# A change to a kernel

A Trainium2 kernel in Tile for eight cores. Each change is traced through the code before it is run; then its result is given, and at the end why.

## The inputs

From the reference program:

~~~python
kernel_name = 'mk_flamingo_gated_d1_seqx_r4_b3d528'
~~~

The reference program's inputs, by name, type and shape, before any split over the cores:

~~~text
x: bfloat16 [4, 512, 256]
ctx_1024: bfloat16 [4, 512, 256]
g_xattn: bfloat16 [1]
g_ffn: bfloat16 [1]
L0_xattn_W_kv: bfloat16 [256, 512]
L0_xattn_W_q: bfloat16 [256, 256]
L0_xattn_W_proj: bfloat16 [256, 256]
L0_xattn_b_proj: bfloat16 [256]
L0_ffn_gate_w: bfloat16 [8, 256]
L0_ffn_w_up: bfloat16 [8, 768, 256]
L0_ffn_w_down: bfloat16 [8, 256, 384]
L0_ffn_sg_gate: bfloat16 [384, 256]
L0_ffn_sg_up: bfloat16 [384, 256]
L0_ffn_sg_down: bfloat16 [256, 384]
~~~

## The kernel

This version passes the check below.

~~~python
import concourse.bass as bass
from concourse import bass_isa, mybir
from concourse.masks import make_identity
BF = mybir.dt.bfloat16
F32 = mybir.dt.float32
ALU = mybir.AluOpType
ACT = mybir.ActivationFunctionType
EPS = 1e-5
SUM_LO = 1e-25
SUM_HI = 1e30
CORES = ("core_a", "core_b", "hbm")
def input_shard_spec():
    return {
        "x": (("core_a", "core_b"), "hbm", None),
        "ctx_1024": (("core_a", "core_b"), None, None),
        "L0_ffn_w_up": (CORES, None, None),
        "L0_ffn_w_down": (CORES, None, None),
    }
def kernel(tc, ins, outs):
    with (
        tc.sbuf_pool(name="const", bufs=1) as cp,
        tc.sbuf_pool(name="work", bufs=2) as wp,
        tc.psum_pool(name="ps_s", bufs=2) as ps_s,
        tc.psum_pool(name="ps_acc", bufs=2) as ps_acc,
        tc.psum_pool(name="ps_w", bufs=2) as ps_w,
        tc.manual_schedule(engines={mybir.EngineType.PE, mybir.EngineType.Activation, mybir.EngineType.DVE, mybir.EngineType.Pool}),
    ):
        body(tc, ins, outs, cp, wp, ps_s, ps_acc, ps_w)
def body(tc, ins, outs, cp, wp, ps_s, ps_acc, ps_w):
    nc = tc.nc
    V, G, A, T, S = nc.vector, nc.gpsimd, nc.scalar, nc.tensor, nc.sync
    out = outs[0]
    n = 128
    def load(eng, shape, src, name):
        t = cp.tile(shape, BF, name=name)
        eng.dma_start(out=t[:], in_=src)
        return t
    x_src = ins["x"][0].rearrange("(t p) d -> p t d", p=128)
    ctx_src = ins["ctx_1024"][0].rearrange("(t p) d -> p t d", p=128)
    kv_src = ins["L0_xattn_W_kv"][:].rearrange("(t p) d -> p t d", p=128)
    x_sb = cp.tile([128, 2, 256], BF, name="x_sb")
    ctx_sb = cp.tile([128, 4, 256], BF, name="ctx_sb")
    wkv = cp.tile([128, 2, 512], BF, name="wkv")
    S.dma_start(out=x_sb[:, 0], in_=x_src[:, 0])
    A.dma_start(out=ctx_sb[:, 0:2], in_=ctx_src[:, 0:2])
    S.dma_start(out=wkv[:, :, 0:256], in_=kv_src[:, :, 0:256])
    A.dma_start(out=ctx_sb[:, 2:4], in_=ctx_src[:, 2:4])
    wq = load(S, [128, 2, 256], ins["L0_xattn_W_q"][:].rearrange("(t p) d -> p t d", p=128), "wq")
    S.dma_start(out=wkv[:, :, 256:512], in_=kv_src[:, :, 256:512])
    S.dma_start(out=x_sb[:, 1], in_=x_src[:, 1])
    up_e = load(S, [128, 6, 256], ins["L0_ffn_w_up"][0].rearrange("(t p) d -> p t d", p=128), "up_e")
    dn_e = load(S, [128, 2, 384], ins["L0_ffn_w_down"][0].rearrange("(t p) f -> p t f", p=128), "dn_e")
    gate_s = load(S, [128, 3, 256], ins["L0_ffn_sg_gate"][:].rearrange("(t p) d -> p t d", p=128), "gate_s")
    up_s = load(S, [128, 3, 256], ins["L0_ffn_sg_up"][:].rearrange("(t p) d -> p t d", p=128), "up_s")
    dn_s = load(S, [128, 2, 384], ins["L0_ffn_sg_down"][:].rearrange("(t p) f -> p t f", p=128), "dn_s")
    wp_sb = load(S, [128, 2, 256], ins["L0_xattn_W_proj"][:].rearrange("(t p) d -> p t d", p=128), "wp_sb")
    bp = load(S, [128, 256], ins["L0_xattn_b_proj"][:].partition_broadcast(128), "bp")
    xb = cp.tile([128, 2, 256], F32, name="xb")
    gw = cp.tile([128, 256], BF, name="gw")
    G.memset(gw[:], 0.0)
    S.dma_start(out=gw[0:8], in_=ins["L0_ffn_gate_w"][:])
    gg = cp.tile([128, 2], BF, name="gg")
    S.dma_start(out=gg[:, 0:1], in_=ins["g_xattn"][:].partition_broadcast(128))
    S.dma_start(out=gg[:, 1:2], in_=ins["g_ffn"][:].partition_broadcast(128))
    ident = cp.tile([128, 128], BF, name="ident")
    make_identity(nc, ident[:])
    nhalf = cp.tile([128, 2], F32, name="nhalf")
    G.memset(nhalf[:], -0.5)
    warm = cp.tile([128, 2], F32, name="warm")
    A.activation(out=warm[:], in_=nhalf[:], func=ACT.Exp)
    mask = cp.tile([128, 8], F32, name="mask")
    G.memset(mask[:], 1.0)
    G.affine_select(out=mask[:], in_=mask[:], compare_op=ALU.is_ge, fill=0.0, base=0, pattern=[[-16, 8]], channel_multiplier=1)
    G.affine_select(out=mask[:], in_=mask[:], compare_op=ALU.is_ge, fill=0.0, base=15, pattern=[[16, 8]], channel_multiplier=-1)
    maskb = cp.tile([128, 8], BF, name="maskb")
    G.tensor_copy(maskb[:], mask[:])
    zer = cp.tile([128, 512], BF, name="zer")
    V.memset(zer[:], 0.0)
    Vp = cp.tile([128, 4, 16, 32], BF, name="Vp")
    sf = cp.tile([128, 4, 512], F32, name="sf")
    pr = cp.tile([128, 4, 512], BF, name="pr")
    mx2 = cp.tile([128, 2, 512], F32, name="mx2")
    oT = cp.tile([128, 128], BF, name="oT")
    onesb = cp.tile([128, 128], BF, name="onesb")
    G.memset(onesb[:], 1.0)
    Va = cp.tile([128, 4, 16, 17], BF, name="Va")
    G.memset(Va[:, :, :, 16:17], 1.0)
    th = cp.tile([128, 2], F32, name="th")
    def rstd_of(mv, k):
        rs = wp.tile([128, 2], F32, name="rs")
        V.tensor_scalar(rs[:, 0:k], mv[:, 0:k, 1], EPS, None, ALU.add)
        G.tensor_tensor(rs[:, 0:k], rs[:, 0:k], nhalf[:, 0:k], ALU.pow)
        return rs
    xn = cp.tile([128, 2, 256], BF, name="xn")
    ln = {}
    def ln1a(t):
        st = wp.tile([128, 1, 6], F32, name="st")
        mv = wp.tile([128, 1, 2], F32, name="mv")
        V.bn_stats(st[:, 0], x_sb[:, t])
        V.bn_aggr(mv[:, 0], st[:, 0])
        ln[t] = mv, rstd_of(mv, 1)
    def ln1b(t):
        mv, rs1 = ln[t]
        V.tensor_scalar(xn[:, t], x_sb[:, t], mv[:, 0, 0:1], rs1[:, 0:1], ALU.subtract, ALU.mult)
    ctxT = cp.tile([128, 2, 512], BF, name="ctxT")
    def ctrans(kh):
        pt = ps_s.tile([128, 2, 2, 128], BF, name="pt", tag="s")
        for k in range(2):
            for c in range(2):
                T.transpose(pt[:, c, k], ctx_sb[:, 2 * kh + k, c * 128 : (c + 1) * 128], ident[:])
        A.copy(ctxT[:, :, kh * 256 : (kh + 1) * 256], pt[:].rearrange("p c k q -> p c (k q)"))
    xnT = cp.tile([128, 2, 256], BF, name="xnT")
    KT = cp.tile([128, 2, 512], BF, name="KT")
    QT = cp.tile([128, 2, 256], BF, name="QT")
    QTm = cp.tile([128, 2, 8, 256], BF, name="QTm")
    def kproj(g, lo, hi, eng):
        pk = ps_w.tile([128, 512], F32, name="pk", tag="w")
        for c in range(2):
            T.matmul(pk[:, lo:hi], lhsT=wkv[:, c, g * 128 : (g + 1) * 128], rhs=ctxT[:, c, lo:hi], start=c == 0, stop=c == 1)
        (A.copy if eng is A else V.tensor_copy)(KT[:, g, lo:hi], pk[:, lo:hi])
    def xtrans(t):
        pt = ps_w.tile([128, 2, 128], BF, name="pt", tag="w")
        for c in range(2):
            T.transpose(pt[:, c], xn[:, t, c * 128 : (c + 1) * 128], ident[:])
        V.tensor_copy(xnT[:, :, t * n : (t + 1) * n], pt[:])
    def qproj(g):
        pq = ps_acc.tile([128, n], F32, name="pq", tag="acc")
        for c in range(2):
            T.matmul(pq[:], lhsT=wq[:, c, g * 128 : (g + 1) * 128], rhs=xnT[:, c, 0:n], start=c == 0, stop=c == 1)
        return pq
    def qproj1():
        pq = ps_w.tile([128, 2, n], F32, name="pq1", tag="w")
        for g in range(2):
            for c in range(2):
                T.matmul(pq[:, g], lhsT=wq[:, c, g * 128 : (g + 1) * 128], rhs=xnT[:, c, n:], start=c == 0, stop=c == 1)
        V.tensor_copy(QT[:, :, n:], pq[:])
    def qmask(g, t, hq, eng, src=None):
        sl = slice(t * n, (t + 1) * n)
        src = QT[:, g, sl] if src is None else src[:]
        hs = slice(4 * hq, 4 * hq + 4)
        eng.tensor_tensor(QTm[:, g, hs, sl], src.unsqueeze(1).to_broadcast([128, 4, n]), maskb[:, hs].unsqueeze(2).to_broadcast([128, 4, n]), ALU.mult)
    def vproj(kk):
        pv = ps_w.tile([128, 2, 256], F32, name="pv", tag="w")
        for j in range(2):
            k = 2 * kk + j
            for c in range(2):
                T.matmul(pv[:, j], lhsT=ctxT[:, c, k * 128 : (k + 1) * 128], rhs=wkv[:, c, 256:512], start=c == 0, stop=c == 1)
        V.tensor_copy(Va[:, 2 * kk : 2 * kk + 2, :, 0:16], pv[:].rearrange("p j (h d) -> p j h d", d=16))
    pes = {}
    Os = [None, None]
    def sunit(ti, u, go=True):
        q, kh = divmod(u, 2)
        g, hq = divmod(q, 2)
        s = ps_s.tile([128, 2, 4, n], F32, name="s", tag="s")
        for j in range(2):
            k = 2 * kh + j
            T.matmul(s[:, j], lhsT=KT[:, g, k * 128 : (k + 1) * 128], rhs=QTm[:, g, 4 * hq : 4 * hq + 4, ti * n : (ti + 1) * n], start=True, stop=True)
        pes[ti, u] = s
        if go:
            eunit(ti, u)
    def eunit(ti, u):
        s = pes[ti, u]
        pe = wp.tile([128, 2, 4, n], BF, name="pe", bufs=8)
        A.activation(out=pe[:], in_=s[:], func=ACT.Exp, scale=0.25)
        pes[ti, u] = pe
    def pvunit(ti, q):
        if q == 0:
            Os[ti] = ps_acc.tile([128, 16, 17], F32, name="O", tag="acc")
        for hh in range(4):
            h = 4 * q + hh
            for k in range(4):
                T.matmul(Os[ti][:, h], lhsT=pes[ti, 2 * q + k // 2][:, k % 2, hh], rhs=Va[:, k, h], start=k == 0, stop=k == 3)
    mine = [cp.tile([128, 768], BF, name=f"mine{k}") for k in range(3)]
    wall = [cp.tile([128, 8, 768], BF, name=f"wall{k}") for k in range(3)]
    wsh = cp.tile([128, 3, 768], BF, name="wsh")
    ofin = [cp.tile([128, 256], BF, name=f"ofin{k}") for k in range(2)]
    oall = [cp.tile([128, 8, 256], BF, name=f"oall{k}") for k in range(2)]
    PIECES = [(0, 0, 128)] + [(1, lo, lo + 32) for lo in (0, 32, 64, 96)]
    gT = cp.tile([128, 2, 8], BF, name="gT")
    def wpiece(dst, gate, up, dn, ft, evac=True):
        pw = ps_w.tile([128, 6, 128], BF, name="pw", tag="w")
        for gu, src in ((0, gate), (1, up)):
            for c in range(2):
                T.transpose(pw[:, 2 * gu + c], src[:, ft, c * 128 : (c + 1) * 128], ident[:])
        for c in range(2):
            T.transpose(pw[:, 4 + c], dn[:, c, ft * 128 : (ft + 1) * 128], ident[:])
        if evac:
            V.tensor_copy(dst, pw[:].rearrange("p a b -> p (a b)"))
        return pw
    with tc.collective(
        replica_groups=[list(range(8))],
        shared_outs=[w[:] for w in wall] + [oall[k][lo:hi] for k, lo, hi in PIECES],
        sems=8,
    ) as cc:
        def own(ft):
            wpiece(mine[ft][:], up_e[:, 0:3], up_e[:, 3:6], dn_e, ft)
            inc = cc.remote_dma_broadcast_einops(wall[ft][:], mine[ft][:], remote_sem=cc.sems[ft], repeat="R p f -> S p R f")
            cc.wait_inc(cc.sems[ft], inc, acquire=[wall[ft][:]])
        def shared(ft, evac=True):
            return wpiece(wsh[:, ft], gate_s, up_s, dn_s, ft, evac)
        def shared_evac(ft, pw):
            V.tensor_copy(wsh[:, ft], pw[:].rearrange("p a b -> p (a b)"))
        def gates():
            pg = ps_w.tile([128, 2, 128], BF, name="pg", tag="w")
            for c in range(2):
                T.transpose(pg[:, c], gw[:, c * 128 : (c + 1) * 128], ident[:])
            V.tensor_copy(gT[:], pg[:, :, 0:8])
        x1s = [cp.tile([128, 256], F32, name=f"x1_{k}") for k in range(2)]
        xTs = [cp.tile([128, 2, n], BF, name=f"xT_{k}") for k in range(2)]
        xcs = [cp.tile([128, 8, 2, n], BF, name=f"xc_{k}") for k in range(2)]
        combs = [cp.tile([128, 8], BF, name=f"comb_{k}") for k in range(2)]
        tmp = {}
        def check(ti):
            sums = Os[ti][:, :, 16]
            cl = wp.tile([128, 16], F32, name="cl")
            V.tensor_scalar(cl[:], sums, SUM_LO, SUM_HI, ALU.max, ALU.min)
            bad = wp.tile([128, 16], BF, name="bad")
            V.tensor_tensor(bad[:], cl[:], sums, ALU.not_equal)
            tmp["bad", ti] = bad
        def flag(ti):
            pn = ps_w.tile([128, 16], F32, name="pn", tag="w")
            T.matmul(pn[:], lhsT=onesb[:], rhs=tmp["bad", ti][:], start=True, stop=True)
            fl = wp.tile([1, 1], mybir.dt.int32, name="fl")
            V.tensor_reduce(fl[:], pn[0:1, :], axis=mybir.AxisListType.X, op=ALU.max)
            tmp["fl", ti] = fl
        def guard(ti):
            reg = nc.values_load(tmp["fl", ti][0:1, 0:1], engines=[mybir.EngineType.PE, mybir.EngineType.Activation, mybir.EngineType.DVE, mybir.EngineType.Pool])
            with tc.If(reg != 0):
                exact(ti, tmp[ti])
        def exact(ti, On):
            ps = ps_w.tile([128, 512], F32, name="ps", tag="w")
            V.memset(Vp[:], 0.0)
            V.tensor_copy(Vp[:, :, :, 0:17], Va[:])
            for q in range(4):
                g, hq = divmod(q, 2)
                for k in range(4):
                    T.matmul(ps[:], lhsT=KT[:, g, k * 128 : (k + 1) * 128], rhs=QTm[:, g, 4 * hq : 4 * hq + 4, ti * n : (ti + 1) * n], start=True, stop=True)
                    V.tensor_copy(sf[:, k], ps[:])
                V.tensor_tensor(mx2[:], sf[:, 0:2], sf[:, 2:4], ALU.max)
                V.tensor_tensor(mx2[:, 0], mx2[:, 0], mx2[:, 1], ALU.max)
                G.partition_all_reduce(mx2[:, 1], mx2[:, 0], 128, bass_isa.ReduceOp.max)
                V.tensor_tensor(sf[:], sf[:], mx2[:, 1].unsqueeze(1).to_broadcast([128, 4, 512]), ALU.subtract)
                A.activation(out=sf[:], in_=sf[:], func=ACT.Tanh, scale=0.125)
                V.tensor_scalar(sf[:], sf[:], -1.0, 1.0, ALU.mult, ALU.add)
                V.reciprocal(sf[:], sf[:])
                V.tensor_scalar(pr[:], sf[:], 2.0, -1.0, ALU.mult, ALU.add)
                for k in range(4):
                    T.matmul(ps[:], lhsT=Vp[:, k, 4 * q : 4 * q + 4], rhs=pr[:, k], start=k == 0, stop=k == 3)
                for h in range(4):
                    V.tensor_copy(oT[32 * h : 32 * h + 32], ps[32 * h : 32 * h + 32, h * n : (h + 1) * n])
                pt = ps[:, 0:128].rearrange("p (h d) -> p h d", d=32)
                T.matmul(ps[:, 0:128], lhsT=oT[:], rhs=ident[:], start=True, stop=True)
                rx = wp.tile([128, 4, 1], F32, name="rx")
                V.reciprocal(rx[:], pt[:, :, 16:17])
                V.tensor_tensor(On[:, q * 64 : (q + 1) * 64].rearrange("p (h d) -> p h d", d=16), pt[:, :, 0:16], rx[:].to_broadcast([n, 4, 16]), ALU.mult)
        def mid1r(ti):
            rec = wp.tile([128, 16, 1], F32, name="rec")
            V.reciprocal(rec[:], Os[ti][:, :, 16:17])
            tmp[ti] = rec
        def mid1(ti):
            O = Os[ti]
            rec = tmp[ti]
            On = wp.tile([128, 256], BF, name="On")
            V.tensor_tensor(On[:].rearrange("p (h d) -> p h d", d=16), O[:, :, 0:16], rec[:].to_broadcast([n, 16, 16]), ALU.mult)
            tmp[ti] = On
        def copyT(ti, dst, src):
            (V.tensor_copy if ti == 0 else A.copy)(dst, src)
        def mid1b(ti):
            pt = ps_w.tile([128, 2, 128], BF, name="pt2", tag="w")
            for c in range(2):
                T.transpose(pt[:, c], tmp[ti][:, c * 128 : (c + 1) * 128], ident[:])
            OnT = wp.tile([128, 2, n], BF, name="OnT")
            copyT(ti, OnT[:], pt[:])
            tmp[ti] = OnT
        def mid2(ti):
            pp = ps_w.tile([128, 256], F32, name="pp", tag="w")
            for c in range(2):
                T.matmul(pp[:], lhsT=tmp[ti][:, c], rhs=wp_sb[:, c], start=c == 0, stop=c == 1)
            x1 = x1s[ti]
            V.scalar_tensor_tensor(x1[:], pp[:], th[:, 0:1], xb[:, ti], ALU.mult, ALU.add)
        def mid2s(ti):
            x1 = x1s[ti]
            st2 = wp.tile([128, 1, 6], F32, name="st2")
            mv2 = wp.tile([128, 1, 2], F32, name="mv2")
            V.bn_stats(st2[:, 0], x1[:])
            V.bn_aggr(mv2[:, 0], st2[:, 0])
            rs2 = rstd_of(mv2, 1)
            tmp[ti] = mv2, rs2
        def mid2b(ti):
            mv2, rs2 = tmp[ti]
            x1 = x1s[ti]
            xn2 = wp.tile([128, 256], BF, name="xn2")
            V.tensor_scalar(xn2[:], x1[:], mv2[:, 0, 0:1], rs2[:, 0:1], ALU.subtract, ALU.mult)
            tmp[ti] = xn2
        def mid3(ti):
            pt = ps_w.tile([128, 2, 128], BF, name="pt3", tag="w")
            for c in range(2):
                T.transpose(pt[:, c], tmp[ti][:, c * 128 : (c + 1) * 128], ident[:])
            V.tensor_copy(xTs[ti][:], pt[:])
        def mid4(ti):
            pl = ps_w.tile([128, 8], F32, name="pl", tag="w")
            for c in range(2):
                T.matmul(pl[:], lhsT=xTs[ti][:, c], rhs=gT[:, c], start=c == 0, stop=c == 1)
            m8 = wp.tile([128, 8], F32, name="m8")
            V.max(m8[:], pl[:])
            nb = wp.tile([128, 1], F32, name="nb")
            V.tensor_scalar(nb[:], m8[:, 0:1], m8[:, 1:2], -0.5, ALU.add, ALU.mult)
            sel = wp.tile([128, 8], F32, name="sel")
            V.tensor_scalar(sel[:], pl[:], m8[:, 1:2], 0.5, ALU.is_ge, ALU.mult)
            sg = wp.tile([128, 8], F32, name="sg")
            A.activation(out=sg[:], in_=pl[:], func=ACT.Tanh, bias=nb[:])
            tmp[ti] = sg, sel
        def mid4b(ti):
            sg, sel = tmp[ti]
            V.scalar_tensor_tensor(combs[ti][:], sg[:], 1.0, sel[:], ALU.add, ALU.mult)
        def mid5(ti, hf, mult=True):
            pc = ps_w.tile([128, 4, n], F32, name="pc", tag="w")
            for q in range(4):
                e = 4 * hf + q
                T.matmul(pc[:, q], lhsT=combs[ti][:, e : e + 1].to_broadcast([n, 128]), rhs=ident[:], start=True, stop=True)
            tmp["pc", ti, hf] = pc
            if not mult:
                return
            for k in range(2):
                mid5k(ti, hf, k)
        def mid5k(ti, hf, ep):
            pc = tmp["pc", ti, hf]
            V.tensor_tensor(
                xcs[ti][:, 4 * hf + 2 * ep : 4 * hf + 2 * ep + 2],
                pc[:, 2 * ep : 2 * ep + 2].unsqueeze(2).to_broadcast([128, 2, 2, n]),
                xTs[ti][:].unsqueeze(1).to_broadcast([128, 2, 2, n]),
                ALU.mult,
            )
        order = [(8, f) for f in range(3)] + [(e, f) for lo in (0, 4) for f in range(3) for e in range(lo, lo + 4)]
        Ys = [None, None]
        hhs = {}
        done = [0, 0]
        def W(e, f):
            return wsh[:, f] if e == 8 else wall[f][:, e]
        def gu_mm(ti, us, big):
            ug = g_mm(ti, us, big)
            u_mm(ti, ug)
            return ug
        def g_mm(ti, us, big=True):
            m = 4 if big else 2
            gu = (ps_s if big else ps_w).tile([128, 2, m, n], F32, name="gu", tag="s" if big else "w")
            for ui, (e, f) in enumerate(us):
                w = W(e, f)
                for k in range(2):
                    T.matmul(gu[:, 0, ui], lhsT=w[:, k * 128 : (k + 1) * 128], rhs=xTs[ti][:, k], start=k == 0, stop=k == 1)
            return us, gu
        def u_mm(ti, ug):
            us, gu = ug
            for ui, (e, f) in enumerate(us):
                w = W(e, f)
                for k in range(2):
                    r = xTs[ti][:, k] if e == 8 else xcs[ti][:, e, k]
                    T.matmul(gu[:, 1, ui], lhsT=w[:, 256 + k * 128 : 256 + (k + 1) * 128], rhs=r, start=k == 0, stop=k == 1)
        def silu(ug):
            us, gu = ug
            nu = len(us)
            h1 = wp.tile([128, 4, n], F32, name="h1", bufs=3)
            A.activation(out=h1[:, :nu], in_=gu[:, 0, :nu], func=ACT.Silu)
            return us, gu, h1
        def mul(ug):
            us, gu, h1 = ug
            nu = len(us)
            hh = wp.tile([128, 4, n], BF, name="hh", bufs=4)
            V.tensor_tensor(hh[:, :nu], h1[:, :nu], gu[:, 1, :nu], ALU.mult)
            return us, hh
        def silu_t(ug):
            us, gu = ug
            nu = len(us)
            tt = wp.tile([128, 4, n], F32, name="tt")
            A.activation(out=tt[:, :nu], in_=gu[:, 0, :nu], func=ACT.Tanh, scale=0.5)
            return us, gu, tt
        def mul_t(ug):
            us, gu, tt = ug
            nu = len(us)
            hh = wp.tile([128, 4, n], BF, name="hh", bufs=4)
            h1 = wp.tile([128, 4, n], F32, name="h1", bufs=3)
            V.scalar_tensor_tensor(h1[:, :nu], tt[:, :nu], 1.0, gu[:, 0, :nu], ALU.add, ALU.mult)
            V.scalar_tensor_tensor(hh[:, :nu], h1[:, :nu], 0.5, gu[:, 1, :nu], ALU.mult, ALU.mult)
            return us, hh
        def y_unit(ti, uh):
            us, hh = uh
            if Ys[ti] is None:
                Ys[ti] = ps_acc.tile([128, 256], F32, name="Y", tag="acc")
            for ui, (e, f) in enumerate(us):
                T.matmul(Ys[ti][:], lhsT=hh[:, ui], rhs=W(e, f)[:, 512:768], start=done[ti] == 0, stop=done[ti] == 26)
                done[ti] += 1
        def fin(ti):
            V.scalar_tensor_tensor(ofin[ti][:], Ys[ti][:], th[:, 1:2], x1s[ti][:], ALU.mult, ALU.add)
            dst = out.rearrange("b (h t) d -> t (b h) d", h=2)
            for j, (k, lo, hi) in enumerate(PIECES):
                if k == ti:
                    inc = cc.remote_dma_broadcast_einops(oall[k][lo:hi], ofin[k][lo:hi], remote_sem=cc.sems[3 + j], repeat="R p f -> S p R f")
                    cc.wait_inc(cc.sems[3 + j], inc, acquire=[oall[k][lo:hi]])
                    S.dma_start(out=dst[k * n + lo : k * n + hi], in_=oall[k][lo:hi])
        def spin(k):
            dm = ps_acc.tile([128, 512], F32, name="dm", tag="acc")
            for _ in range(k):
                T.matmul(dm[:], lhsT=zer[:, 0:128], rhs=zer[:], start=True, stop=True)
        spin(6)
        ln1a(0)
        ln1b(0)
        ctrans(0)
        ctrans(1)
        xtrans(0)
        kproj(0, 0, 256, A)
        pq = qproj(0)
        kproj(0, 256, 512, A)
        qmask(0, 0, 0, V, pq)
        pq1 = qproj(1)
        V.tensor_copy(QT[:, 1, 0:n], pq1[:])
        sunit(0, 0)
        qmask(0, 0, 1, V, pq)
        sunit(0, 1)
        ln1a(1)
        kproj(1, 0, 512, V)
        ln1b(1)
        qmask(1, 0, 0, G)
        qmask(1, 0, 1, G)
        sunit(0, 2)
        vproj(0)
        sunit(0, 3)
        vproj(1)
        xtrans(1)
        sunit(0, 4)
        sunit(0, 5)
        own(0)
        pvunit(0, 0)
        qproj1()
        sunit(0, 6)
        for g in range(2):
            for hq in range(2):
                qmask(g, 1, hq, V if g + hq == 0 else G)
        pvunit(0, 1)
        own(1)
        sunit(0, 7)
        A.activation(out=th[:], in_=gg[:], func=ACT.Tanh)
        for t in range(2):
            G.tensor_scalar(xb[:, t], bp[:], th[:, 0:1], None, ALU.mult)
            G.tensor_tensor(xb[:, t], xb[:, t], x_sb[:, t], ALU.add)
        gates()
        own(2)
        sunit(1, 0)
        pvunit(0, 2)
        sunit(1, 1)
        pvunit(0, 3)
        check(0)
        mid1r(0)
        sunit(1, 2)
        flag(0)
        mid1(0)
        p0 = shared(0, False)
        guard(0)
        mid1b(0)
        shared_evac(0, p0)
        sunit(1, 3)
        mid2(0)
        mid2s(0)
        pvunit(1, 0)
        sunit(1, 4)
        shared(1)
        sunit(1, 5)
        pvunit(1, 1)
        sunit(1, 6)
        mid2b(0)
        mid3(0)
        p2 = shared(2, False)
        mid4(0)
        shared_evac(2, p2)
        sunit(1, 7)
        pvunit(1, 2)
        mid4b(0)
        u0 = g_mm(0, order[0:3])
        mid5(0, 0)
        u_mm(0, u0)
        u0 = silu(u0)
        groups = [order[i : i + 4] for i in range(3, 27, 4)]
        g = g_mm(0, groups[0])
        pvunit(1, 3)
        u_mm(0, g)
        g = silu(g)
        u0 = mul(u0)
        h0 = mul(g)
        mid5(0, 1, False)
        g1 = silu(gu_mm(0, groups[1], True))
        y_unit(0, u0)
        check(1)
        mid1r(1)
        flag(1)
        mid1(1)
        y_unit(0, h0)
        g2 = silu(gu_mm(0, groups[2], True))
        guard(1)
        mid1b(1)
        h1 = mul(g1)
        mid5k(0, 1, 0)
        mid5k(0, 1, 1)
        y_unit(0, h1)
        g3 = silu(gu_mm(0, groups[3], True))
        h2 = mul(g2)
        mid2(1)
        h3 = mul(g3)
        mid2s(1)
        y_unit(0, h2)
        g4 = silu(gu_mm(0, groups[4], True))
        y_unit(0, h3)
        h4 = mul(g4)
        mid2b(1)
        g5 = silu(gu_mm(0, groups[5], True))
        mid3(1)
        y_unit(0, h4)
        mid4(1)
        groups = [order[0:3]] + [order[i : i + 4] for i in range(3, 23, 4)]
        a = silu(gu_mm(1, groups[0], True))
        mid4b(1)
        prev = mul(g5)
        mid5(1, 0)
        b = g_mm(1, groups[1])
        y_unit(0, prev)
        u_mm(1, b)
        b = silu(b)
        a = mul(a)
        fin(0)
        b = mul(b)
        c = g_mm(1, groups[2])
        y_unit(1, a)
        u_mm(1, c)
        c = mul(silu(c))
        mid5(1, 1, False)
        mid5k(1, 1, 0)
        mid5k(1, 1, 1)
        y_unit(1, b)
        d = gu_mm(1, groups[3], True)
        d = mul(silu(d))
        y_unit(1, c)
        prev = d
        for us in groups[4:]:
            cur = mul(silu(gu_mm(1, us, True)))
            y_unit(1, prev)
            prev = cur
        e0 = mul(silu(gu_mm(1, order[23:25], False)))
        e1 = mul(silu(gu_mm(1, order[25:27], False)))
        y_unit(1, prev)
        y_unit(1, e0)
        y_unit(1, e1)
        fin(1)
~~~

## The check

Each version is built for the chip and then run in the instruction-level simulator with its race detector on. The run must end, and the outputs must be finite and agree with the reference within bounds. A version can fail by a data race, a semaphore race, a deadlock, NaN or inf, wrong values, a read of memory that it has not written, or a refusal by the build. The simulator fills memory that was never written with NaN and refuses most reads of bytes that still belong to an earlier tile. Tile gives a tile its slot at its first write; tiles of one tag take their slots in the order in which the code first writes them, while other ready work may be reordered; a deadlock over slots is found when the kernel is built.

## Change 1, to the kernel above

~~~diff
--- before.py
+++ after.py
@@ -86,6 +86,7 @@
     Va = cp.tile([128, 4, 16, 17], BF, name="Va")
     G.memset(Va[:, :, :, 16:17], 1.0)
     th = cp.tile([128, 2], F32, name="th")
+    hth = cp.tile([128, 1], F32, name="hth")
     def rstd_of(mv, k):
         rs = wp.tile([128, 2], F32, name="rs")
         V.tensor_scalar(rs[:, 0:k], mv[:, 0:k, 1], EPS, None, ALU.add)
@@ -207,8 +208,8 @@
             V.tensor_copy(gT[:], pg[:, :, 0:8])
         x1s = [cp.tile([128, 256], F32, name=f"x1_{k}") for k in range(2)]
         xTs = [cp.tile([128, 2, n], BF, name=f"xT_{k}") for k in range(2)]
-        xcs = [cp.tile([128, 8, 2, n], BF, name=f"xc_{k}") for k in range(2)]
-        combs = [cp.tile([128, 8], BF, name=f"comb_{k}") for k in range(2)]
+        accs = [cp.tile([128, 256], F32, name=f"acc_{k}") for k in range(2)]
+        combs = [cp.tile([128, 8], F32, name=f"comb_{k}") for k in range(2)]
         tmp = {}
         def check(ti):
             sums = Os[ti][:, :, 16]
@@ -306,35 +307,16 @@
             nb = wp.tile([128, 1], F32, name="nb")
             V.tensor_scalar(nb[:], m8[:, 0:1], m8[:, 1:2], -0.5, ALU.add, ALU.mult)
             sel = wp.tile([128, 8], F32, name="sel")
-            V.tensor_scalar(sel[:], pl[:], m8[:, 1:2], 0.5, ALU.is_ge, ALU.mult)
+            V.tensor_scalar(sel[:], pl[:], m8[:, 1:2], hth[:], ALU.is_ge, ALU.mult)
             sg = wp.tile([128, 8], F32, name="sg")
             A.activation(out=sg[:], in_=pl[:], func=ACT.Tanh, bias=nb[:])
             tmp[ti] = sg, sel
         def mid4b(ti):
             sg, sel = tmp[ti]
             V.scalar_tensor_tensor(combs[ti][:], sg[:], 1.0, sel[:], ALU.add, ALU.mult)
-        def mid5(ti, hf, mult=True):
-            pc = ps_w.tile([128, 4, n], F32, name="pc", tag="w")
-            for q in range(4):
-                e = 4 * hf + q
-                T.matmul(pc[:, q], lhsT=combs[ti][:, e : e + 1].to_broadcast([n, 128]), rhs=ident[:], start=True, stop=True)
-            tmp["pc", ti, hf] = pc
-            if not mult:
-                return
-            for k in range(2):
-                mid5k(ti, hf, k)
-        def mid5k(ti, hf, ep):
-            pc = tmp["pc", ti, hf]
-            V.tensor_tensor(
-                xcs[ti][:, 4 * hf + 2 * ep : 4 * hf + 2 * ep + 2],
-                pc[:, 2 * ep : 2 * ep + 2].unsqueeze(2).to_broadcast([128, 2, 2, n]),
-                xTs[ti][:].unsqueeze(1).to_broadcast([128, 2, 2, n]),
-                ALU.mult,
-            )
-        order = [(8, f) for f in range(3)] + [(e, f) for lo in (0, 4) for f in range(3) for e in range(lo, lo + 4)]
-        Ys = [None, None]
-        hhs = {}
-        done = [0, 0]
+        order = [(8, f) for f in range(3)] + [(e, f) for e in range(8) for f in range(3)]
+        Ys = {}
+        pend = []
         def W(e, f):
             return wsh[:, f] if e == 8 else wall[f][:, e]
         def gu_mm(ti, us, big):
@@ -354,7 +336,7 @@
             for ui, (e, f) in enumerate(us):
                 w = W(e, f)
                 for k in range(2):
-                    r = xTs[ti][:, k] if e == 8 else xcs[ti][:, e, k]
+                    r = xTs[ti][:, k]
                     T.matmul(gu[:, 1, ui], lhsT=w[:, 256 + k * 128 : 256 + (k + 1) * 128], rhs=r, start=k == 0, stop=k == 1)
         def silu(ug):
             us, gu = ug
@@ -384,13 +366,19 @@
             return us, hh
         def y_unit(ti, uh):
             us, hh = uh
-            if Ys[ti] is None:
-                Ys[ti] = ps_acc.tile([128, 256], F32, name="Y", tag="acc")
             for ui, (e, f) in enumerate(us):
-                T.matmul(Ys[ti][:], lhsT=hh[:, ui], rhs=W(e, f)[:, 512:768], start=done[ti] == 0, stop=done[ti] == 26)
-                done[ti] += 1
+                if f == 0:
+                    Ys[ti, e] = ps_acc.tile([128, 256], F32, name="Y", tag="acc")
+                T.matmul(Ys[ti, e][:], lhsT=hh[:, ui], rhs=W(e, f)[:, 512:768], start=f == 0, stop=f == 2)
+                if f == 2:
+                    pend.append((ti, e))
+        def flush():
+            while pend:
+                ti, e = pend.pop(0)
+                base, w = (x1s[ti], th[:, 1:2]) if e == 8 else (accs[ti], combs[ti][:, e : e + 1])
+                dst = ofin[ti] if e == 7 else accs[ti]
+                V.scalar_tensor_tensor(dst[:], Ys[ti, e][:], w, base[:], ALU.mult, ALU.add)
         def fin(ti):
-            V.scalar_tensor_tensor(ofin[ti][:], Ys[ti][:], th[:, 1:2], x1s[ti][:], ALU.mult, ALU.add)
             dst = out.rearrange("b (h t) d -> t (b h) d", h=2)
             for j, (k, lo, hi) in enumerate(PIECES):
                 if k == ti:
@@ -439,6 +427,7 @@
         own(1)
         sunit(0, 7)
         A.activation(out=th[:], in_=gg[:], func=ACT.Tanh)
+        G.tensor_scalar(hth[:], th[:, 1:2], 0.5, None, ALU.mult)
         for t in range(2):
             G.tensor_scalar(xb[:, t], bp[:], th[:, 0:1], None, ALU.mult)
             G.tensor_tensor(xb[:, t], xb[:, t], x_sb[:, t], ALU.add)
@@ -474,77 +463,63 @@
         sunit(1, 7)
         pvunit(1, 2)
         mid4b(0)
-        u0 = g_mm(0, order[0:3])
-        mid5(0, 0)
-        u_mm(0, u0)
-        u0 = silu(u0)
+        u0 = silu_t(gu_mm(0, order[0:3], True))
         groups = [order[i : i + 4] for i in range(3, 27, 4)]
-        g = g_mm(0, groups[0])
         pvunit(1, 3)
-        u_mm(0, g)
-        g = silu(g)
-        u0 = mul(u0)
-        h0 = mul(g)
-        mid5(0, 1, False)
-        g1 = silu(gu_mm(0, groups[1], True))
-        y_unit(0, u0)
+        g0 = silu(gu_mm(0, groups[0], True))
+        u0 = mul_t(u0)
         check(1)
         mid1r(1)
+        mid1(1)
+        g1 = silu(gu_mm(0, groups[1], True))
         flag(1)
-        mid1(1)
+        y_unit(0, u0)
+        h0 = mul(g0)
+        flush()
         y_unit(0, h0)
         g2 = silu(gu_mm(0, groups[2], True))
         guard(1)
         mid1b(1)
+        flush()
         h1 = mul(g1)
-        mid5k(0, 1, 0)
-        mid5k(0, 1, 1)
         y_unit(0, h1)
         g3 = silu(gu_mm(0, groups[3], True))
         h2 = mul(g2)
+        flush()
         mid2(1)
+        y_unit(0, h2)
         h3 = mul(g3)
         mid2s(1)
-        y_unit(0, h2)
+        flush()
         g4 = silu(gu_mm(0, groups[4], True))
         y_unit(0, h3)
         h4 = mul(g4)
+        flush()
         mid2b(1)
         g5 = silu(gu_mm(0, groups[5], True))
         mid3(1)
         y_unit(0, h4)
         mid4(1)
-        groups = [order[0:3]] + [order[i : i + 4] for i in range(3, 23, 4)]
-        a = silu(gu_mm(1, groups[0], True))
+        h5 = mul(g5)
+        flush()
+        a = silu(gu_mm(1, order[0:3], True))
         mid4b(1)
-        prev = mul(g5)
-        mid5(1, 0)
-        b = g_mm(1, groups[1])
-        y_unit(0, prev)
-        u_mm(1, b)
-        b = silu(b)
-        a = mul(a)
+        y_unit(0, h5)
+        prev = mul(a)
+        flush()
         fin(0)
-        b = mul(b)
-        c = g_mm(1, groups[2])
-        y_unit(1, a)
-        u_mm(1, c)
-        c = mul(silu(c))
-        mid5(1, 1, False)
-        mid5k(1, 1, 0)
-        mid5k(1, 1, 1)
-        y_unit(1, b)
-        d = gu_mm(1, groups[3], True)
-        d = mul(silu(d))
-        y_unit(1, c)
-        prev = d
-        for us in groups[4:]:
+        for us in groups[:5]:
             cur = mul(silu(gu_mm(1, us, True)))
+            flush()
             y_unit(1, prev)
             prev = cur
         e0 = mul(silu(gu_mm(1, order[23:25], False)))
+        flush()
         e1 = mul(silu(gu_mm(1, order[25:27], False)))
         y_unit(1, prev)
+        flush()
         y_unit(1, e0)
+        flush()
         y_unit(1, e1)
+        flush()
         fin(1)
~~~

### Trace

1. Hunks in order.
 - New `hth` tile, [128,1] F32, in the const pool.
 - `xcs` (8 x 2 x 128 BF16 = 4096 B, twice) removed. `accs` (1024 B, twice) added. `combs` becomes F32.
 - `mid4`: the constant 0.5 becomes the pointer scalar `hth[:]`.
 - `mid5`, `mid5k` and their `ps_w` tiles removed. `order` becomes expert-major. `Ys` becomes a dict, `pend` a list, `done` goes.
 - `u_mm`: the moving operand is always `xTs[ti][:, k]`.
 - `y_unit`: one `acc` PSUM tile per (ti, e), with start at f == 0 and stop at f == 2. `flush` is new. `fin` loses its arithmetic.
 - A Pool write of `hth` after `th`.
 - The tail schedule is rewritten. `silu_t` and `mul_t` are used for the first group, and `mid1(1)` comes before `flag(1)`.

2. Is `hth` written before it is read, and is it legal? `G.tensor_scalar(hth[:], th[:, 1:2], 0.5, None, ALU.mult)` follows the Tanh that writes all of `th`. Both tiles are SBUF, so Pool may touch them. `mid4(0)` comes far later, and the tile dependency orders DVE behind Pool. In `V.tensor_scalar(sel[:], pl[:], m8[:, 1:2], hth[:], ...)` both pointers are F32. The Trainium skill's Vector page requires two [P,1] scalars to share a dtype, and they do. The only tensor input is `pl` in PSUM.

3. Does the arithmetic still give the reference value? Before, the gate weight multiplied the up-projection input, and `fin` multiplied the sum by `th[:, 1:2]`. The up path enters the product linearly, so the weight can move to the output. Now `combs` = (tanh + 1) * is_ge * 0.5 * th1, the old weight times th1. `Ys` has tokens on partitions, since `lhsT=hh[:, ui]` is [ff, token], and `combs[ti][:, e:e+1]` is one value per token. The shared expert uses `th[:, 1:2]` with base `x1s`, so the residual enters once. Experts 0 to 6 add into `accs`, and expert 7 writes `ofin`. Expert 8 comes first in `order`, so `accs` is written before its first read. The F32 weight loses less precision than the BF16 one did. The values agree.

4. Does `flush` use legal operands? `in0` is PSUM, `in1` SBUF and the scalar SBUF F32, so there is one PSUM tensor input. In-place `accs` is the same address element by element in F32, with no shifted overlap. The output is F32 or BF16 in SBUF. These are legal.

5. Is the PSUM accumulation right? Each Y is [128,256] F32, 1024 B padded to its own bank. Within an expert f runs 0, 1, 2: start clears the bank's bits, then two adds follow. Groups crossing a `y_unit` boundary, such as (1,0) in h0 and (1,1), (1,2) in h1, have no other start in that bank between them, because the other live Y holds the other slot. A new start in a bank needs the old tile released.

6. Do two `acc` slots suffice, given that PE runs in code order? The `acc` tiles open in this order: dm, pq, pq1, O0, O1, Y(0,8), Y(0,0), and so on. Y(0,8) needs O0 free, and its last reader is `mid1(0)`. Y(0,0) needs O1 free: `check(1)`, `mid1r(1)` and `mid1(1)` are all emitted before `y_unit(0, h0)`, and `exact` reads no `Os`.
 - h0 = (0,0),(0,1),(0,2),(1,0): Y(0,1) needs Y(0,8) drained, and `flush()` stands just before.
 - h1 = (1,1),(1,2),(2,0),(2,1): Y2 needs Y0, flushed after `mid1b(1)`.
 - h2 = (2,2),(3,0..2): Y3 needs Y1, flushed before `mid2(1)`.
 - h3 = (4,0..2),(5,0): needs Y2 and Y3, flushed after `mid2s(1)`.
 - h4 = (5,1),(5,2),(6,0),(6,1): Y6 needs Y4, flushed after `h4 = mul(g4)`.
 - h5 = (6,2),(7,0..2): Y7 needs Y5, flushed after `h5 = mul(g5)`.

 For the first tile the drains always come earlier.

7. Same for ti = 1. `flush()` before `fin(0)` drains Y6 and Y7, so `ofin[0]` is complete. Trip 1 writes Y(1,8). Trip 2 flushes it, then writes Y0 and Y1. Trip 3: flush Y0, then Y2. Trip 4: flush Y1, then Y3. Trip 5: flush Y2 and Y3, then Y4 and Y5. After e0 a flush takes Y4, and `prev` (19:23) opens Y6. A flush takes Y5, and e0 = (6,2),(7,0) opens Y7. A flush takes Y6, e1 = (7,1),(7,2) closes Y7, and the last flush writes `ofin[1]` before `fin(1)`. All 27 units are covered, and no slot cycle appears.

8. Do the `ps_s` slots hang? u0 and g0 take the slots of s(1,6) and s(1,7), freed by their Exp. g1 needs u0, whose last reader `mul_t` is emitted before. g2 needs g0 (`h0 = mul(g0)`), g3 needs g1, g4 needs g2, g5 needs g3, a needs g4, and the loop's first trip needs g5 (`h5`). Every multiply precedes the allocation waiting on it. e0 and e1 use `ps_w`, each one 2 KiB bank, and nothing from `mid5` holds that tag any longer.

9. Work buffers. `hh` has four: h3 needs u0's consumed, done by `y_unit(0, u0)`; h4 needs h0's, h5 needs h1's, and `mul(a)` needs h2's, all consumed earlier. At the end prev, e0 and e1 are three live. `h1` has three: g0's, the one in `mul_t`, then g1's; g2's takes the slot of the one in `mul_t`, which is free earlier. `tt` has two and is used once. Space falls by 8 KiB for `xcs` and grows by about 6 KiB, so no total is needed.

10. Is `silu_t`/`mul_t` right? tt = tanh(g/2); h1 = (tt + 1) * g; hh = 0.5 * h1 * up, which is silu(g) * up. With nu = 3 only columns 0 to 2 are written, and `y_unit` reads only those. Each DVE instruction has one PSUM tensor.

11. Does moving `mid1(1)` break `tmp`? `flag(1)` reads `tmp["bad", 1]` and `guard(1)` reads `tmp[1]`, which is On by then. `mid1b`, `mid2`, `mid2s`, `mid2b`, `mid3`, `mid4` and `mid4b` keep their order. `mid4b(1)` precedes every (1, e < 8) flush, and `xTs[1]` is written before `a`. Y(0,1) is open across the `If`, but of the PSUM pools the block touches only `ps_w`, so nothing inside waits on a later flush for an `acc` slot.

12. Do the engine orders cross? PE's g1 waits for `mul_t`, which is ahead of `check(1)` on DVE; `check(1)` waits for `pvunit(1,3)`, which is ahead of g0 on PE. Each flush waits for matmuls emitted earlier. `wall[2]` is read sooner, but `own(2)` with its acquire still comes first. The lines of the acquire are unchanged.

13. No fault is found. The riskiest new access is the reuse of two `acc` banks by nine Y tiles per token half, closed by the `flush()` before each `y_unit` that opens a bank again. The likely result is that the check passes.

Verdict before the run: it passes the check (chance of passing: 90 in 100).

### Result

The version passed the check.

## Why change 1 passed

A near version deadlocked:

~~~text
concourse.bass_interp.DeadlockException: Deadlock detected!
Tile Y_809 (needed by I-810, InstMatmult from kernel.py::372) is waiting for a slot of tag 'acc' of pool 'ps_acc' (bufs=2); all of that tag's slots are held by Y_799, Y_805.
If the tiles on a line above must be live at the same time, raise bufs= for their tag or give some of them another tag.
Core 0, ins I-812, InstMatmult from kernel.py::332 deadlocked waiting for instruction I-810, InstMatmult from kernel.py::372 to start in instruction I-812
Core 0, ins I-813, InstMatmult from kernel.py::332 deadlocked waiting for instruction I-812, InstMatmult from kernel.py::332 to start in instruction I-813
[cut]
~~~

From that version to this one:

~~~diff
--- before.py
+++ after.py
@@ -476,4 +476,5 @@
         y_unit(0, u0)
         h0 = mul(g0)
+        flush()
         y_unit(0, h0)
         g2 = silu(gu_mm(0, groups[2], True))
@@ -517,4 +518,5 @@
         e1 = mul(silu(gu_mm(1, order[25:27], False)))
         y_unit(1, prev)
+        flush()
         y_unit(1, e0)
         flush()
~~~

Nine Y tiles per token half share the two slots of tag `acc`. In this kernel's code order each new Y after Y(0,0) finds an older one already drained, and that drain is the `V.scalar_tensor_tensor` in `flush()`. One tight place is `y_unit(0, h0)`: `groups[0]` is (0,0),(0,1),(0,2),(1,0), so it opens Y(0,0) and then Y(0,1) while Y(0,8) still needs its drain. The `flush()` after `h0 = mul(g0)` drains Y(0,8) first.

The near version lacks that line, so the next drain stands after `guard(1)` and `mid1b(1)`. It also lacks the `flush()` before `y_unit(1, e0)`, but the matmuls that the message names come before that place, so the message does not show whether that line was needed. Its message fits this place: Y_799 and Y_805 (likely Y(0,8) and Y(0,0)) hold both slots, and Y_809 (likely Y(0,1)) waits at I-810. The next blocked matmuls, I-812 and I-813, come from another line, as `g2 = silu(gu_mm(0, groups[2], True))` does after the single unit (1,0).

PE then never reaches `guard(1)`, which names PE and DVE among its engines, and the drain lies behind that `If`. That the `If` closes the cycle is likely, since the message is cut.

The deciding rule, two slots both held, comes from the message and the code. The build found it, so no program reaches a chip.

The trace in hindsight. The forecast was right. Step 6 decided it: it placed Y(0,1) in the last unit of h0, saw that Y(0,8) must be drained first, and named the `flush()` that stands just before. Recounted, h0 to h5 and the five loop trips of step 7 open Y tiles as stated, and the 27 units fill nine tiles. Step 11 saw the `If` but only asked what waits inside it, not that a drain behind it would be too late. Step 12 rested on unchanged lines about the acquire. The pass settles, for the simulator, the slot, operand and value doubts of steps 2 to 10. It settles nothing about the chip.

To carry over. When one long accumulator becomes several short ones in a two-slot PSUM tag, list which tile each new one displaces and check that its drain is emitted before the opening matmul, above all where an `If` over the same engines would otherwise stand between them.
